# A change to a kernel

A Trainium2 kernel in raw Bass. Each change is traced through the code before it is run; then its result is given, and at the end why.

## The inputs

From the reference program:

~~~python
kernel_name = 'mk_conv_preact_d2_conv_nhwc192_42a537'
~~~

The reference program's inputs, by name, type and shape:

~~~text
x: float32 [4, 32, 32, 192]
L0_conv_W_in: float32 [192, 768]
L0_conv_conv_w: float32 [384, 1, 3, 3]
L0_conv_conv_b: float32 [384]
L0_conv_W_x: float32 [384, 44]
L0_conv_W_dt: float32 [12, 384]
L0_conv_b_dt: float32 [384]
L0_conv_A_log: float32 [384, 16]
L0_conv_D_param: float32 [384]
L0_conv_W_out: float32 [384, 192]
L0_conv_gamma: float32 [384]
L0_conv_beta: float32 [384]
L1_conv_W_in: float32 [192, 384]
L1_conv_b_in: float32 [384]
L1_conv_conv_w: float32 [384, 1, 3, 3]
L1_conv_ln_g: float32 [384]
L1_conv_ln_b: float32 [384]
L1_conv_W_out: float32 [384, 192]
L1_conv_b_out: float32 [192]
~~~

## The kernel

This version passes the check below. Parts that the changes do not touch are left out, as marked.

~~~python
from contextlib import ExitStack
import concourse.bass as bass
from concourse import mybir
F32 = mybir.dt.float32
I32 = mybir.dt.int32
ALU = mybir.AluOpType
ACT = mybir.ActivationFunctionType
AX = mybir.AxisListType
NB, HH, WW, DM = 4, 32, 32, 192
DI, NS, RK = 384, 16, 12
PX = HH * WW
NPOS = NB * PX
P = 128
CT = DI // P
MP, MT = 96, DM // 96
NX = 512
HP, WP = HH + 2, WW + 2
# ... lines 18 to 20 left out
TC = 32
# ... lines 22 to 24 left out
PARTS = ((0, 20), (20, 32))
# ... lines 26 to 34 left out
INNER = {"conv_w0": CT * 9, "conv_w1": CT * 9, "w_x": CT * XD, "a_log": CT * NS, "w_out0": CT * DM, "w_out1": CT * DM,
# ... lines 36 to 38 left out
def unpack(packed, columns):
    parts, at = {}, 0
    for name, n in columns.items():
        tiles = 1 if name in ("ident", "group_avg") else CT if columns is INNER else MT
        part = packed[:, at:at + n]
        parts[name] = part if tiles == 1 or n == tiles else part.rearrange("p (t n) -> p t n", t=tiles)
# ... lines 45 to 52 left out
def wait_carriers(nc, t, spare):
    places = iter(range(spare.shape[-1]))
    def free_place():
        place = next(places)
        return spare[:, place:place + 1]
    one = t.gn_eps[0:1, 0:1]
    return (lambda: nc.vector.memset(free_place(), 0.0),
            lambda: nc.scalar.activation(free_place(), one, ACT.Copy),
            lambda: nc.gpsimd.tensor_tensor(free_place(), one, one, ALU.mult))
def load_normalise_and_convolve(nc, t, sems, d, x, dst, y):
    VEC, TEN = (0, 1), 2
    ORDER = (0, TEN, 1)
    TAPS = [(i, j) for i in range(3) for j in range(3)]
    ROWS = HH // 2
    ITEMS, RING = 2 * CT, 3
    with ExitStack() as ctx:
        sem = lambda what: ctx.enter_context(nc.semaphore(f"c_{what}"))
        sb = lambda what, shape: ctx.enter_context(nc.sbuf_tensor(f"c_{what}", shape, F32))
        psum = lambda what, shape: ctx.enter_context(nc.psum_tensor(f"c_{what}", shape, F32))
        pad = [sb(f"pad{c}", [P, HP, WP]) for c in range(CT)]
        diag = sb("diag", [P, len(TAPS), P])
# ... lines 74 to 76 left out
        ring, conv_ps, group_ps = psum("ring", [P, RING, NX]), psum("conv", [P, 2, ROWS, WW]), psum("group", [MP, MT])
# ... lines 78 to 81 left out
        taps_done, activated = [sem(f"taps_done{c}") for c in VEC], sem("activated")
# ... lines 83 to 85 left out
        cols = lambda half: slice(half * NX, (half + 1) * NX)
# ... lines 87 to 93 left out
        def _(pool):
# ... lines 95 to 100 left out
            for k in range(len(TAPS)):
                pool.tensor_scalar(diag[:, k, :], t.ident[:, :], t.conv_w0[:, TEN, k:k + 1], None, ALU.mult).then_inc(diags, 1)
            pool.tensor_scalar(t.conv_w1, t.conv_w1, GAIN / 4 * (1 - DECAY ** 2), 1.0, ALU.mult, ALU.mult).then_inc(sems.fills, 1)
            pool.tensor_scalar(t.d_skip, t.d_skip, float(NDIR), 1.0, ALU.mult, ALU.mult).then_inc(sems.fills, 1)
            pool.wait_ge(sems.fills, 5)
        @block.tensor
        def _(pe):
# ... lines 108 to 114 left out
            def project(b):
                pe.wait_ge(normed, MT * (b + 1))
                for c in ORDER:
                    for half in range(2):
                        place = item(0, c, half) % RING
                        after(pe, ring_read, item(b, c, half) - RING + 1)
                        for k in range(MT):
                            last = pe.matmul(ring[:, place, :], t.w_in0[:, k, c * P:(c + 1) * P], x[:, k, b, cols(half)],
                                             start=(k == 0), stop=(k == MT - 1))
                        last.then_inc(ring_ready, 1)
            def convolve(b, half):
                if half == 0:
                    pe.wait_ge(ring_read, item(b, TEN, 1) + 1)
                    after(pe, finished, b)
                    if isinstance(b, int) and b == 0:
                        pe.wait_ge(diags, len(TAPS))
                for k, (i, j) in enumerate(TAPS):
                    last = pe.matmul(conv_ps[:, half, :, :], diag[:, k, :],
                                     pad[TEN][:, half * ROWS + i:(half + 1) * ROWS + i, j:j + WW],
                                     start=(k == 0), stop=(k == len(TAPS) - 1))
                last.then_inc(conv_ready, 1)
            def turn(b, ahead):
# ... lines 137 to 139 left out
                convolve(b, 0)
                if ahead is not None:
                    group_variances(ahead)
                convolve(b, 1)
# ... lines 144 to 151 left out
        def _(dve):
# ... lines 153 to 162 left out
            def group_spread(b):
# ... lines 164 to 168 left out
                dve.tensor_tensor(spread[:, :], spread[:, :], spread[:, :], ALU.mult).then_inc(group_steps, 1)
                dve.wait_ge(group_steps, 4 * b + 3)
                dve.tensor_tensor(spread[:, :], spread[:, :], channel[:, :, 1], ALU.add).then_inc(group_steps, 1)
            def group_rstds(b):
# ... lines 173 to 177 left out
                dve.scalar_tensor_tensor(offset[:, :], group_mean[:, :], -1.0, rstd[:, :], ALU.mult, ALU.mult).then_inc(offset_steps, 1)
                for kept, value in ((t.gn_mean, group_mean), (t.gn_rstd, rstd)):
                    dve.tensor_copy(kept[:, :, bass.ds(b, 1)], value[:, :, None])
            def convolve(b, c, taps):
                if taps.start == 0:
                    dve.wait_ge(ring_read, item(b, c, 1) + 1)
                for k in taps:
                    (i, j) = TAPS[k]
                    window, out = pad[c][:, i:i + HH, j:j + WW], dst[:, b, c, :, :]
                    if k:
                        dve.wait_ge(taps_done[c], b * len(TAPS) + k)
                        dve.scalar_tensor_tensor(out, window, t.conv_w0[:, c, k:k + 1], out, ALU.mult, ALU.add
                                                 ).then_inc(taps_done[c], 1)
                    else:
                        dve.tensor_scalar(out, window, t.conv_w0[:, c, k:k + 1], t.conv_b0[:, c:c + 1], ALU.mult, ALU.add
                                          ).then_inc(taps_done[c], 1)
            def turn(b, ahead):
                convolve(b, 0, range(0, 1))
                if ahead is not None:
                    channel_statistics(ahead)
                convolve(b, 0, range(1, 5))
                if ahead is not None:
                    group_spread(ahead)
                convolve(b, 0, range(5, 9))
                convolve(b, 1, range(0, 2))
                if ahead is not None:
                    group_rstds(ahead)
                convolve(b, 1, range(2, 9))
# ... lines 206 to 218 left out
        def _(act):
# ... lines 220 to 232 left out
            def pad_image(b, c):
                for half in range(2):
                    place = item(0, c, half) % RING
                    act.wait_ge(ring_ready, item(b, c, half) + 1)
                    if half == 0:
                        if c == TEN:
                            after(act, conv_ready, 2 * b)
                        else:
                            after(act, taps_done[c], b * len(TAPS))
                    act.activation(pad[c][:, 1 + half * ROWS:1 + (half + 1) * ROWS, 1:1 + WW],
                                   ring[:, place, :].rearrange("p (h w) -> p h w", w=WW), ACT.Copy).then_inc(ring_read, 1)
            def finish(b, c):
                out = dst[:, b, c, :, :]
                if c == TEN:
# ... lines 247 to 250 left out
                else:
                    act.wait_ge(taps_done[c], (b + 1) * len(TAPS))
# ... lines 253 to 259 left out
            def turn(b, ahead):
# ... lines 261 to 265 left out
                finish(b, TEN)
                if ahead is not None:
                    pad_image(ahead, 0)
                    pad_image(ahead, TEN)
# ... lines 270 to 274 left out
            for place, name, loaded in ((t.model_params, "model_params", model_loaded), (t.inner_params, "inner_params", inner_loaded),
                                        (t.w_dt, "w_dt", w_dt_loaded)):
                act.dma_start(place[:, :], d[name]).then_inc(loaded, 16)
# ... lines 278 to 282 left out
            for place, c in enumerate(ORDER):
                act.wait_ge(borders, place + 1)
# ... lines 285 to 291 left out
def selective_scans(nc, t, u, y):
    REST = NS - 1
    with ExitStack() as ctx:
        sem = lambda what: ctx.enter_context(nc.semaphore(f"ssm_{what}"))
        sb = lambda what, shape, dt=F32: ctx.enter_context(nc.sbuf_tensor(f"ssm_{what}", shape, dt))
# ... lines 297 to 329 left out
        def line(v, c, r, k=slice(None)):
# ... lines 331 to 335 left out
        segs = lambda r: slice(r * NB, (r + 1) * NB)
# ... lines 337 to 346 left out
        def inside(part):
            return slice(*PARTS[part])
        def columns(part, r):
            return slice(TC - PARTS[part][1], TC - PARTS[part][0]) if r % 2 else inside(part)
# ... lines 351 to 380 left out
        def _(pool):
            def head(c):
                pool.wait_ge(weighed[0], CT * c + 1)
                pool.wait_ge(saved[0], c + 1)
                pool.tensor_tensor(drive0[:, :, :, 0], carry[:, 0, :, :], ones, ALU.mult).then_inc(driven[0], 1)
                pool.wait_ge(dtu_ready, NDIR * (c + 1))
                for k in range(CT):
                    pool.wait_ge(weighed[0], CT * c + k + 1)
                    here = drive0[:, k, :, 1:1 + TC]
                    pool.tensor_tensor(here, here, dtu[:, k, :, :], ALU.mult).then_inc(driven[0], 1)
            def rest(c, part):
                n_in = length(part)
                def unit(n, p):
                    q = unit_of(c, part, n)
                    pool.wait_ge(weighed[1], q + 3)
                    here = drives[p][:, :, :, 1:1 + n_in]
                    pool.tensor_tensor(here, here, dtu[:, :, :, inside(part)], ALU.mult).then_inc(driven[1], 1)
                    pool.wait_ge(saved[1], q + 1)
                    pool.tensor_tensor(drives[p][:, :, :, 0], carry[:, bass.ds(n, 1), :, :].rearrange("p o k s -> p (o k) s"),
                                       ones, ALU.mult).then_inc(driven[1], 1)
                states(pool, REST, unit)
                unit(REST, 1)
            for k in range(CT):
                b = NB - 1
                pool.tensor_scalar(y[:, b, k, :, :], u[:, b, k, :, :], t.d_skip[:, k:k + 1], 1.0, ALU.mult, ALU.mult
# ... lines 406 to 408 left out
        def _(act):
# ... lines 410 to 432 left out
            def logarithms(i):
                load_tables(EXP_AND_LN)
                act.wait_ge(corrected, i + 1)
                for k in range(CT):
                    here = decay0[:, k, :, 1:1 + TC]
                    act.activation(here, here, ACT.Ln).then_inc(ln_done, 1)
# ... lines 439 to 462 left out
            def rest(c, part):
                n_in = length(part)
                here = slice(1 + PARTS[part][0], 1 + PARTS[part][1])
                def gate(n, p):
                    for k in range(CT):
                        last = act.activation(gates(p, n_in)[:, k, :, :], cum[:, k, :, here], ACT.Tanh, bias=t.half_log_guard[:, :],
                                              scale=a_half[:, k, n:n + 1] if isinstance(n, int) else a_half[:, k, bass.ds(n, 1)])
                    last.then_inc(tanh_done[1], 1)
                def decay(n, p):
                    for k in range(CT):
                        last = act.activation(decays[:, p, k, :, 1:1 + n_in], dt[:, k, :, here], ACT.Exp,
# ... lines 474 to 506 left out
        def _(pe):
# ... lines 508 to 524 left out
            def spread(place, n, first, inner, done):
# ... lines 526 to 528 left out
                pe.matmul(place[:, 0:SEG * size], factor[0:XD, row:row + 1].broadcast_to([XD, P]), xd[:, :, inner],
                          start=True, stop=True).then_inc(done, 1)
            def head(c):
                pe.wait_ge(xd_moved, c + 1)
                after(pe, weighed[0], CT * c)
                spread(ps_b[:, 0, :], 0, 0, slice(0, TC), b_ready[0])
                project_x(c + 1)
                after(pe, hc_ready[0], CT * c)
                spread(ps_c[:, 0, :], 0, NS, slice(0, TC), c_ready[0])
# ... lines 538 to 574 left out
        def _(dve):
            def scan(out, factor, term):
                return dve.tensor_tensor_scan(out, factor, term, 0.0, ALU.mult, ALU.add)
            def add_log(c, k):
                dve.wait_ge(ln_done, CT * c + k + 1)
                dve.scalar_tensor_tensor(dt[:, k, :, 1:1 + TC], pre[:, k, :, :], 0.0, decay0[:, k, :, 1:1 + TC], ALU.max, ALU.add
                                         ).then_inc(log_added, 1)
            def add_correction(c, k):
                here = dt[:, k, :, 1:1 + TC]
                dve.wait_ge(log_added, CT * c + k + 1)
                dve.tensor_tensor(here, here, soft[:, k, :, :], ALU.subtract).then_inc(dt_ready, 1)
            def correct(i):
                dve.wait_ge(rounded, CT * (i + 1))
                for k in range(CT):
                    last = dve.scalar_tensor_tensor(soft[:, k, :, :], decay0[:, k, :, 1:1 + TC], -1.0, soft[:, k, :, :], ALU.add,
                                                    ALU.subtract)
                last.then_inc(corrected, 1)
            def weigh_by_u(c):
                for r in range(NDIR):
                    dve.tensor_tensor(in_order(dtu[:, :, segs(r), :], r), in_order(dt[:, :, segs(r), 1:1 + TC], r), line(u, c, r),
                                      ALU.mult).then_inc(dtu_ready, 1)
            def add_first(c, r):
# ... lines 597 to 600 left out
                place = line(y, c, r)
                dve.tensor_tensor(place, in_order(gate0[:, :, segs(r), :], r), place, ALU.add).then_inc(added, 1)
# ... lines 603 to 606 left out
            def scores(c):
# ... lines 608 to 611 left out
                dve.tensor_tensor(slowest[:, 0, :], a_slow[:, 0, :], min_cum[:, 1, :], ALU.mult).then_inc(score_steps, 1)
                dve.tensor_tensor(slowest[:, 1:3, :], a_slow[:, 1:2, :].broadcast_to([P, 2, CT]), min_cum[:, :, :], ALU.mult
# ... lines 614 to 622 left out
            def weigh_first(c, k):
# ... lines 624 to 626 left out
                dve.scalar_tensor_tensor(drive0[:, k, :, 1:1 + TC], gate0[:, k, :, :], 1.0,
                                         ps_b[:, 0, :].rearrange("p (s w) -> p s w", w=TC), ALU.add, ALU.mult).then_inc(weighed[0], 1)
# ... lines 629 to 632 left out
            def read_first(c, k):
# ... lines 634 to 637 left out
                dve.tensor_tensor(gate0[:, k, :, :], h0[:, k, :, 1:1 + TC], ps_c[:, 0, :].rearrange("p (s w) -> p s w", w=TC), ALU.mult
# ... lines 639 to 667 left out
            def rest(c, part):
                n_in = length(part)
                before = unit_of(c, part, 1)
                def weigh(n, p):
# ... lines 672 to 674 left out
                    dve.scalar_tensor_tensor(drives[p][:, :, :, 1:1 + n_in], gates(p, n_in), 1.0, for_tiles(ps_b[:, p, :], n_in),
                                             ALU.add, ALU.mult).then_inc(weighed[1], 1)
                def scan_and_read(n, p):
# ... lines 678 to 686 left out
                    dve.tensor_tensor(hc(n_in), h[:, :, :, 1:1 + n_in], for_tiles(ps_c[:, p, :], n_in), ALU.mult
# ... lines 688 to 703 left out
                for r in range(NDIR):
                    place = line(y, c, r)[:, :, :, columns(part, r)]
                    if r == NDIR // 2:
                        dve.wait_ge(rest_added, (2 * c + part) * NDIR + r + 1)
                    dve.tensor_tensor(place, in_order(ps_y[:, :, segs(r), inside(part)], r), place, ALU.add).then_inc(rest_added, 1)
            dve.wait_ge(a_exp, 1)
            dve.tensor_scalar(a_half[:, :, :], a_neg[:, :, :], -0.5, None, ALU.mult).then_inc(a_steps, 1)
            dve.memset(seg_mask[:, :], 1.0).then_inc(masked, 1)
            dve.wait_ge(a_steps, 1)
            dve.tensor_scalar(a_neg[:, :, :], a_neg[:, :, :], -1.0, None, ALU.mult).then_inc(a_steps, 1)
# ... lines 714 to 719 left out
            dve.memset(decay0[:, :, :, 0], 0.0).then_inc(setup, 1)
            dve.memset(decays[:, :, :, :, 0], 0.0).then_inc(setup, 1)
            dve.memset(cum[:, :, :, TC], 0.0).then_inc(setup, 1)
            dve.tensor_scalar(half_ident[:, :], t.ident, 0.5, None, ALU.mult).then_inc(setup, 1)
            dve.wait_ge(setup, CT + SETUP)
            dve.wait_ge(a_steps, 5)
            correct(0)
            rows(dve, head, rest)
def gate_mix_and_project(nc, t, sems, d, out, y, u):
    VEC, TEN = (0, 1), 2
    TAPS = [(i, j) for i in range(3) for j in range(3)]
    ROWS = HH // 2
# ... lines 732 to 739 stand in the diff
        sb = lambda what, shape: ctx.enter_context(nc.sbuf_tensor(f"t_{what}", shape, F32))
        psum = lambda what, shape: ctx.enter_context(nc.psum_tensor(f"t_{what}", shape, F32))
        whole_u = u[:, :, :, :, :].rearrange("p b k h w -> p (b k h w)")
        x = whole_u[0:MP, 0:MT * NPOS].rearrange("p (k b n) -> p k b n", k=MT, b=NB)
        turned = whole_u[:, MT * NPOS:MT * NPOS + CT * PX].rearrange("p (k w h) -> p k w h", k=CT, w=WW)
        factor = whole_u[:, MT * NPOS + CT * PX:].rearrange("p (l i) -> p l i", i=WW)
        xz, xn = t.xz, sb("xn", [MP, MT, PX])
        pad = [sb(f"pad{c}", [P, HP, WP]) for c in range(CT)]
        diag = sb("diag", [P, len(TAPS), P])
        square, gate_space = sb("square", [P, CT, NX]), sb("gate", [P, 2 * CT * NX])
        gate = gate_space[:, :].rearrange("p (a k n) -> p a k n", a=2, k=CT)
        sum_y, sum_square, rstd = sb("sum_y", [P, 2, NX]), sb("sum_square", [P, NX]), sb("rstd", [P, 2, NX])
        ema = [sb("ema_w", [P, CT, HH, WW]), sb("ema_h", [P, CT, WW, HH])]
# ... lines 753 to 759 left out
        conv_ps = psum("conv_ps", [P, 2, ROWS, WW])
# ... lines 761 to 773 left out
        taps_done = [sem(f"taps_done{c}") for c in VEC]
# ... lines 775 to 780 left out
        cols = lambda half: slice(half * NX, (half + 1) * NX)
        rows = lambda half: slice(half * ROWS, (half + 1) * ROWS)
        part = lambda b, half, k=slice(None): y[:, b, k, rows(half), :]
# ... lines 784 to 787 left out
        end_var = {0: [out_banks[:, m, :] for m in range(MT)], LAST: [mean_ps[:, :], var_ps[:, :]]}
        end_square = lambda half, k: ema[0][:, k, rows(half), :].rearrange("p h w -> p (h w)")
        end_rstd = [ema[1][:, 0, rows(half), :].rearrange("p h w -> p (h w)") for half in range(2)]
        last_out = [out_ps, conv_ps[0:MP, :, :, :].rearrange("p a h w -> p a (h w)")]
        FINAL = 2 * NB
        def gate_n(j, half):
            return 2 * j + half
        def final_n(b, half):
            return FINAL + 2 * b + half
        def z_item(j, half, c):
            return (ITEMS * j if j < 2 else 2 * ITEMS * j - ITEMS) + half * CT + c
        def pad_item(i, c, half):
            return 2 * ITEMS * i + (2 * ITEMS if i < LAST else ITEMS) + 2 * c + half
        def pixel_item(c, axis, bank):
            return pad_item(LAST, CT, 0) + 4 * ON_PE.index(c) + 2 * axis + bank
        def gate_p(j, half):
            return (4 * j - 4 if j > 1 else 2 * j) + half
# ... lines 805 to 812 stand in the diff
            eng.tensor_tensor(y[:, b, k, :, :], y[:, b, k, :, :], ema[1][:, k, :, :].rearrange("p w h -> p h w"), ALU.add
                              ).then_inc(mixed_columns[k], 1)
        @block.sync
        def _(sp):
            for b in range(NB):
                sp.dma_start(x[:, :, b, :], d["x"].rearrange("(k p) (b n) -> p k b n", p=MP, b=NB)[:, :, b, :]
                             ).then_inc(sems.x_again[b], 16)
            for b in range(NB):
                sp.wait_ge(out_read, 2 * final_p(b, 1) + 2)
                sp.dma_start(out.rearrange("(k p) (b n) -> p k b n", p=MP, b=NB)[:, :, b, :], x[:, :, b, :]
                             ).then_inc(sems.out_done, 16)
            sp.wait_ge(sems.out_done, 16 * NB)
        @block.gpsimd
        def _(pool):
            def sums_of_tiles(n):
                j, half = n // 2, n % 2
                after(pool, mean_ready, n - 1 if n > 3 else 0)
                done, here = 2 * (n - 2), sum_y[:, half, :]
                pool.tensor_tensor(here, line(j, half, 0), line(j, half, 1), ALU.add).then_inc(sum_y_done, 1)
                pool.wait_ge(sum_y_done, done + 1)
                pool.tensor_tensor(here, here, line(j, half, 2), ALU.add).then_inc(sum_y_done, 1)
            def sums_of_squares(n):
                after(pool, var_ready, n if n > 2 else 0)
                done = 2 * (n - 2)
                pool.wait_ge(squared, n - 1)
                pool.tensor_tensor(sum_square[:, :], square[:, 0, :], square[:, 1, :], ALU.add).then_inc(sum_square_done, 1)
                pool.wait_ge(sum_square_done, done + 1)
                pool.tensor_tensor(sum_square[:, :], sum_square[:, :], square[:, 2, :], ALU.add).then_inc(sum_square_done, 1)
# ... lines 841 to 848 left out
            for k in range(len(TAPS)):
                pool.tensor_scalar(diag[:, k, :], t.ident, t.conv_w1[:, TEN, k:k + 1], 1.0, ALU.mult, ALU.mult).then_inc(diags, 1)
# ... lines 851 to 855 left out
            for b in range(LAST):
                mix_columns(pool, b, TEN)
        @block.scalar
        def _(act):
# ... lines 860 to 873 left out
            def reciprocal_std(n, place, variance):
                act.wait_ge(var_ready, n + 1)
                act.activation(place, variance, ACT.Ln, bias=eps).then_inc(log_done, 1)
                act.wait_ge(log_done, n + 1)
                act.activation(place, place, ACT.Exp, scale=-0.5).then_inc(rstd_ready, 1)
# ... lines 879 to 881 left out
            def rstd_of_final(b, half):
                n = final_n(b, half)
# ... lines 884 to 911 left out
            def pad_tile(i, c):
                for half in range(2):
                    item = pad_item(i, c, half)
                    act.wait_ge(ring_ready, item + 1)
                    if c == TEN:
                        after(act, conv_ready, 2 * i)
                    else:
                        after(act, taps_done[c], len(TAPS) * i)
                    act.activation(pad[c][:, 1 + half * ROWS:1 + (half + 1) * ROWS, 1:1 + WW],
                                   ring[:, item % 2, :].rearrange("p (h w) -> p h w", w=WW), ACT.Identity,
                                   bias=t.b_in1[:, c:c + 1]).then_inc(ring_read, 1)
                if c != TEN:
                    act.wait_ge(ring_read, pad_item(i, c, 1) + 1)
                    act.activation(y[:, i, c, :, :], pad[c][:, 0:HH, 0:WW], ACT.Copy, scale=t.conv_w1[:, c, 0:1]
                                   ).then_inc(taps_done[c], 1)
            def turned_free(i):
                after(act, ema_steps[1], ema_done(i) - CT - 1 if i else 0)
            def finish_conv(i, half):
                act.wait_ge(conv_ready, 2 * i + half + 1)
                turned_free(i)
                act.activation(y[:, i, TEN, rows(half), :], conv_ps[:, half, :, :], ACT.Copy).then_inc(conv_read, 1)
                act.activation(turned[:, TEN, :, rows(half)].rearrange("p w h -> p h w"), conv_ps[:, half, :, :], ACT.Copy
                               ).then_inc(conv_read, 1)
            def exchange(i, c):
                act.wait_ge(taps_done[c], len(TAPS) * (i + 1))
                turned_free(i)
                act.activation(turned[:, c, :, :].rearrange("p w h -> p h w"), y[:, i, c, :, :], ACT.Copy
                               ).then_inc(turned_ready, 1)
            def first_turn():
# ... lines 941 to 965 left out
                pad_tile(0, TEN)
# ... lines 967 to 971 left out
                exchange(0, 0)
# ... lines 973 to 978 left out
                exchange(0, 1)
            def turn(i):
# ... lines 981 to 987 left out
                squares(b, 0, final_n(b, 0))
                rstd_of_final(b, 0)
                finish_conv(i, 1)
                squares(b, 1, final_n(b, 1))
                rstd_of_final(b, 1)
                exchange(i, 0)
                group_rstds(j)
                load_tables(SILU)
                exchange(i, 1)
            def copy_by_pixel(c):
                for axis in range(2):
                    for bank in range(2):
                        item = pixel_item(c, axis, bank)
                        act.wait_ge(ring_ready, item + 1)
                        after(act, along_h, ON_PE.index(c))
                        act.activation(by_pixel[:, axis, 4 * bank:4 * bank + 4, :].rearrange("p q c -> p (q c)"), ring[:, item % 2, :], ACT.Copy
                                       ).then_inc(ring_read, 1)
            def copy_along_w(c):
                act.wait_ge(along_w, ON_PE.index(c) + 1)
                act.activation(y[:, LAST, c, :, :], conv_ps[:, :, :, :].rearrange("p a h w -> p (a h) w"), ACT.Copy).then_inc(w_copied, 1)
            def last_turn():
                i, b = LAST, NB - 2
                load_tables(EXP_AND_LN)
                for c in range(CT):
                    pad_tile(i, c)
                for half in range(2):
                    finish_conv(i, half)
                act.wait_ge(gated, CT * 2 * NB)
                copy_by_pixel(TEN)
                exchange(i, 0)
# ... lines 1018 to 1027 stand in the diff
            for i in range(1, LAST):
                turn(i)
            last_turn()
        @block.tensor
        def _(pe):
            def mean_of_sums(n):
                pe.wait_ge(sum_y_done, 2 * (n - 2) + 2)
                after(pe, centred, n - 2)
                pe.matmul(mean_ps[:, :], avg, sum_y[:, n % 2, :], start=True, stop=True).then_inc(mean_ready, 1)
            def variance_of_sums(n):
                pe.wait_ge(sum_square_done, 2 * (n - 2) + 2)
                after(pe, log_done, n if n > 2 else 0)
                pe.matmul(var_ps[:, :], avg, sum_square[:, :], start=True, stop=True).then_inc(var_ready, 1)
            def mean_of_tiles(b, half):
                n = final_n(b, half)
                if half == 0:
                    for c in range(CT):
                        pe.wait_ge(mixed_columns[c], b + 1)
                pe.wait_ge(centred, n - 2)
                for k in range(CT):
                    last = pe.matmul(mean_ps[:, :], avg, part(b, half, k), start=(k == 0), stop=(k == CT - 1))
                last.then_inc(mean_ready, 1)
            def variance_of_tiles(b, half):
                n = final_n(b, half)
                pe.wait_ge(squared, n - 1)
                pe.wait_ge(log_done, n)
                for k in range(CT):
                    last = pe.matmul(var_ps[:, :], avg, square[:, k, :], start=(k == 0), stop=(k == CT - 1))
                last.then_inc(var_ready, 1)
            def mean_of_end(b, half):
                for place, k in enumerate((TEN, 0, 1)):
                    if b == LAST:
                        pe.wait_ge(mixed_columns[k], NB)
                    last = pe.matmul(end_mean[half], avg, part(b, half, k), start=(place == 0), stop=(place == CT - 1))
                last.then_inc(mean_ready, 1)
            def variance_of_end(end, b, half):
                for k in range(CT):
                    pe.wait_ge(squared_tiles, CT * (2 * end + half) + k + 1)
                    last = pe.matmul(end_var[b][half], avg, end_square(half, k), start=(k == 0), stop=(k == CT - 1))
                last.then_inc(var_ready, 1)
            def z(j, half, tiles):
                after(pe, xz_ready, MT * j)
                for c in tiles:
                    item = z_item(j, half, c)
                    after(pe, ring_read, item - 1)
                    for k in range(MT):
# ... lines 1074 to 1086 left out
            def project_final(b, half):
                pe.wait_ge(gammas, CT)
                pe.wait_ge(centred, final_n(b, half) - 1)
# ... lines 1090 to 1106 left out
            def convolve(i, half):
                if half == 0:
                    pe.wait_ge(ring_read, pad_item(i, TEN, 1) + 1)
                    pe.wait_ge(group_log, i + 1)
                    after(pe, conv_read, 4 * i)
                    if i == 0:
                        pe.wait_ge(diags, len(TAPS))
                for k, (di, dj) in enumerate(TAPS):
                    last = pe.matmul(conv_ps[:, half, :, :], diag[:, k, :],
                                     pad[TEN][:, half * ROWS + di:(half + 1) * ROWS + di, dj:dj + WW],
                                     start=(k == 0), stop=(k == len(TAPS) - 1))
                last.then_inc(conv_ready, 1)
# ... lines 1119 to 1124 left out
            def turn_to_pixels(c):
                if c == TEN:
                    pe.wait_ge(conv_read, 4 * NB)
                else:
                    pe.wait_ge(turned_ready, len(VEC) * LAST + VEC.index(c) + 1)
                for axis in range(2):
                    for bank in range(2):
                        item = pixel_item(c, axis, bank)
                        pe.wait_ge(ring_read, item - 1)
                        for q in range(4):
                            at = 4 * (4 * bank + q)
                            chunk = (turned[:, c, at:at + 4, :] if axis else y[:, LAST, c, at:at + 4, :]).rearrange("p l i -> p (l i)")
                            last = pe.transpose(ring[:, item % 2, q * P:(q + 1) * P], chunk, t.ident)
                        last.then_inc(ring_ready, 1)
            def mix_along(c, axis):
                at = ON_PE.index(c)
                pe.wait_ge(ring_read, pixel_item(c, axis, 1) + 1)
                pe.wait_ge(kernel_steps, 5)
                if axis:
                    pe.wait_ge(w_copied, at + 1)
                elif at:
                    pe.wait_ge(mixed_columns[ON_PE[at - 1]], NB)
                else:
                    pe.wait_ge(conv_read, 4 * NB)
                for q in range(BLOCKS):
                    last = pe.matmul(conv_bank[q // 4][:, (q % 4) * P:(q % 4 + 1) * P], by_pixel[:, axis, q, :], kernels[:, axis, :],
                                     start=True, stop=True)
                last.then_inc(along_h if axis else along_w, 1)
            def first_turn():
# ... lines 1154 to 1178 left out
                project_local(0, TEN)
                project_gate(1, 1)
                mean_of_sums(5)
                convolve(0, 0)
                variance_of_sums(5)
                mean_of_sums(6)
                convolve(0, 1)
# ... lines 1186 to 1190 left out
            def turn(i):
# ... lines 1192 to 1197 left out
                project_local(i, TEN)
                project_gate(j, 1)
                convolve(i, 0)
                mean_of_tiles(b, 0)
                convolve(i, 1)
                mean_of_tiles(b, 1)
                variance_of_tiles(b, 0)
                project_final(b, 0)
                group_means(j)
                variance_of_tiles(b, 1)
                project_final(b, 1)
                group_variances(j)
            def last_turn():
                i, b = LAST, NB - 2
                for c in range(CT):
# ... lines 1213 to 1219 stand in the diff
                for half in range(2):
# ... lines 1221 to 1226 stand in the diff
                pe.wait_ge(out_read, 2 * final_p(i, 0))
                for half in range(2):
                    pe.wait_ge(centred_tiles, CT * (4 if half else 3))
                    for m in range(MT):
                        for k in range(CT):
                            last = pe.matmul(last_out[half][:, m, :], t.w_out1[:, k, m * MP:(m + 1) * MP], part(i, half, k),
                                             start=(k == 0), stop=(k == CT - 1))
                    last.then_inc(projected, 1)
                    variance_of_end(1, i, half)
            first_turn()
            for i in range(1, LAST):
                turn(i)
            last_turn()
        @block.vector
        def _(dve):
            def normalise_for_z(b):
                dve.wait_ge(sems.x_again[b], 16)
                dve.wait_ge(ring_ready, z_item(b, 0, 0) if b < 2 else z_item(b - 1, 1, 2) + 1)
                for k in range(MT):
                    dve.tensor_scalar(xz[:, k, :], x[:, k, b, :], t.gn_mean[:, k, b:b + 1], t.gn_rstd[:, k, b:b + 1],
                                      ALU.subtract, ALU.mult).then_inc(xz_ready, 1)
            def centre(b, half, n):
                dve.wait_ge(mean_ready, n + 1)
                dve.tensor_tensor(lines(b, half), lines(b, half), mean_ps[:, None, :].broadcast_to([P, CT, NX]), ALU.subtract
                                  ).then_inc(centred, 1)
            def centre_end(b, half, n):
                dve.wait_ge(mean_ready, n + 1)
                for k in range(CT):
                    here = line(b, half, k)
                    dve.tensor_tensor(here, here, end_mean[half], ALU.subtract).then_inc(centred_tiles, 1)
            def gate_norm_scale(j, half, factors):
                n = gate_n(j, half)
                dve.wait_ge(rstd_ready, n + 1)
                for k in range(CT):
                    here = line(j, half, k)
                    dve.scalar_tensor_tensor(here, here, t.gamma0[:, k:k + 1], factors, ALU.mult, ALU.mult).then_inc(scaled, 1)
# ... lines 1263 to 1266 left out
            def centre_gate(n):
                centre(n // 2, n % 2, n)
            def apply_gate(j, half):
                n = gate_n(j, half)
                for k in range(CT):
                    here = line(j, half, k)
# ... lines 1273 to 1277 left out
                    dve.scalar_tensor_tensor(here, here, t.beta0[:, k:k + 1], gate[:, half, k, :], ALU.add, ALU.mult).then_inc(gated, 1)
            def residual_gate(j, half):
                p = gate_p(j, half)
                here = x[:, :, j, cols(half)]
                dve.wait_ge(sems.x_again[j], 16)
                dve.wait_ge(projected, p + 1)
                dve.tensor_tensor(here, out_ps, here, ALU.add).then_inc(out_read, 2)
# ... lines 1285 to 1291 left out
            def residual_final(b, half, factors=None, product=out_ps):
                n, p = final_n(b, half), final_p(b, half)
# ... lines 1294 to 1296 left out
                dve.tensor_tensor(product, product, factors[0:MP, None, :].broadcast_to([MP, MT, NX]), ALU.mult).then_inc(weighed, 1)
                dve.wait_ge(weighed, n - FINAL + 1)
                for m in range(MT):
                    here = x[:, m, b, cols(half)]
                    dve.scalar_tensor_tensor(here, product[:, m, :], shift[:, m:m + 1], here, ALU.add, ALU.add).then_inc(out_read, 1)
            def group_spread(i):
# ... lines 1303 to 1307 left out
                dve.tensor_tensor(spread[:, :], spread[:, :], spread[:, :], ALU.mult).then_inc(group_steps, 1)
                dve.wait_ge(group_steps, 4 * i + 3)
                dve.tensor_tensor(spread[:, :], spread[:, :], channel[:, :, 1], ALU.add).then_inc(group_steps, 1)
            def normalise_for_local(i):
                dve.wait_ge(group_rstd_ready, i + 1)
                after(dve, ring_ready, pad_item(i - 1, TEN, 1) + 1 if i else 0)
                for k in range(MT):
                    dve.tensor_scalar(xn[:, k, :], x[:, k, i, :], group_mean[:, k:k + 1], group_rstd[:, k:k + 1],
                                      ALU.subtract, ALU.mult).then_inc(xn_ready, 1)
            def convolve(i, c, taps):
                for k in taps:
                    di, dj = TAPS[k]
                    window, here = pad[c][:, di:di + HH, dj:dj + WW], y[:, i, c, :, :]
                    dve.wait_ge(taps_done[c], len(TAPS) * i + k)
                    dve.scalar_tensor_tensor(here, window, t.conv_w1[:, c, k:k + 1], here, ALU.mult, ALU.add
                                             ).then_inc(taps_done[c], 1)
            zeros_first = factor.rearrange("p l i -> p (l i)")
            def forward(place, source, count):
                dve.tensor_tensor_scan(place, zeros_first[:, 0:place.shape[-1]], source, 0.0, ALU.mult, ALU.add).then_inc(*count)
            def backward(place, count):
                forward(place[:, ::-1], place[:, ::-1], count)
            def mixing_kernels():
                ends = kernels[:, 1, :].rearrange("p (l i) -> p l i", i=WW)[:, :, WW - 1]
                dve.wait_ge(factors, 2)
                forward(kernels[:, 1, :], t.ident, (kernel_steps, 1))
                dve.wait_ge(kernel_steps, 1)
                dve.tensor_scalar(ends, ends, 1 / (1 - DECAY ** 2), None, ALU.mult).then_inc(kernel_steps, 1)
                dve.wait_ge(kernel_steps, 2)
                backward(kernels[:, 1, :], (kernel_steps, 1))
                dve.wait_ge(kernel_steps, 3)
                dve.scalar_tensor_tensor(kernels[:, 0, :], t.ident, MIX_X, kernels[:, 1, :], ALU.mult, ALU.add).then_inc(kernel_steps, 2)
            def ema_forward(b, axis):
# ... lines 1340 to 1369 stand in the diff
                dve.tensor_tensor(y[:, LAST, c, :, :], conv_ps[:, :, :, :].rearrange("p a h w -> p (a h w)")
                                  .rearrange("p (w h) -> p h w", h=HH), y[:, LAST, c, :, :], ALU.add).then_inc(mixed_columns[c], 1)
            def first_turn():
                for half in range(2):
                    centre_end(0, half, half)
                dve.memset(factor, DECAY).then_inc(factors, 1)
                dve.wait_ge(factors, 1)
                dve.memset(factor[:, :, 0], 0.0).then_inc(factors, 1)
                for half in range(2):
                    scale_end(half)
                apply_gate(0, 0)
                dve.wait_ge(shift_product, 1)
                dve.tensor_tensor(shift[:, :], mean_ps[0:MP, 0:MT], t.b_out1, ALU.add).then_inc(shift_ready, 1)
# ... lines 1383 to 1396 left out
                convolve(0, 0, range(1, 4))
                scale_gate(4)
                residual_gate(1, 0)
                convolve(0, 0, range(4, 7))
                centre_gate(5)
                residual_gate(1, 1)
                convolve(0, 0, range(7, 9))
                normalise_for_z(2)
                convolve(0, 1, range(1, 3))
                scale_gate(5)
                centre_gate(6)
                convolve(0, 1, range(3, 6))
# ... lines 1409 to 1411 left out
                convolve(0, 1, range(6, 9))
                scale_gate(7)
                normalise_for_local(1)
            def turn(i):
                j, b = i + 1, i - 1
                ema_forward(b, 0)
                ema_forward(b, 1)
                apply_gate(j, 0)
                ema_backward(b, 0)
                apply_gate(j, 1)
                ema_backward(b, 1)
                residual_gate(j, 0)
                mix_rows(b)
                for c in VEC:
                    mix_columns(dve, b, c)
                residual_gate(j, 1)
                convolve(i, 0, range(1, 5))
                centre(b, 0, final_n(b, 0))
                convolve(i, 0, range(5, 9))
                centre(b, 1, final_n(b, 1))
                convolve(i, 1, range(1, 4))
                if j < LAST:
# ... lines 1434 to 1436 left out
                convolve(i, 1, range(4, 9))
                residual_final(b, 1)
                normalise_for_local(j)
            def last_turn():
                i, b = LAST, NB - 2
                for axis in range(2):
                    ema_forward(b, axis)
                convolve(i, 0, range(1, 9))
                for axis in range(2):
                    ema_backward(b, axis)
                mix_rows(b)
                for c in VEC:
# ... lines 1449 to 1469 stand in the diff
                    residual_final(i, half, end_rstd[half], last_out[half])
            first_turn()
            for i in range(1, LAST):
                turn(i)
            last_turn()
def build(nc, d, out):
    with ExitStack() as ctx:
        sb = lambda name, shape, dt=F32: ctx.enter_context(nc.sbuf_tensor(name, shape, dt))
        sem = lambda name: ctx.enter_context(nc.semaphore(name))
        sems = Names()
        sems.x_in = [sem(f"x_in{b}") for b in range(NB)]
        sems.x_again = [sem(f"x_again{b}") for b in range(NB)]
# ... lines 1482 to 1497 left out
        u = sb("u", [P, NB, CT, HH, WW])
        y = sb("y", [P, NB, CT, HH, WW])
# ... lines 1500 to 1510 left out
def kernel(**inputs):
# ... lines 1512 to 1517 left out
    def pack(columns, rows):
# ... lines 1519 to 1521 left out
        return np.ascontiguousarray(np.concatenate(parts, axis=1))
# ... lines 1523 to 1531 left out
    return np.ascontiguousarray(r.results[0]["out"].T).reshape(NB, HH, WW, DM)
~~~

## The check

Each version is built for the chip and then run in the instruction-level simulator with its race detector on. The run must end, and the outputs must be finite and agree with the reference within bounds. A version can fail by a data race, a semaphore race, a deadlock, NaN or inf, wrong values, a read of memory that it has not written, or a refusal by the build. The simulator fills memory that was never written with NaN and refuses most reads of bytes that still belong to an earlier tile. The race detector takes semaphore waits and drains, with what follows from them, as order. Queue order serves between TensorE's matmuls and transposes, except in the row-tile case below; on another engine it does not order a compute instruction's write after an earlier compute instruction's read, whatever the distance. It also counts as data races, when nothing orders them, two engines on one PSUM bank and 32-partition quadrant, reads included; two matmuls from different row tiles of one tiling mode into one bank and quadrant; and two Pool instructions in which different Q7 cores both read or both write the same 16 partitions, the cores being counted from each operand's start partition. A wait on an engine's compute instruction covers its earlier compute instructions. Most reads of SBUF or PSUM bytes last written under another tensor's name are refused, padding included.

## Change 1, to the kernel above

~~~diff
--- before.py
+++ after.py
@@ -732,8 +732,7 @@
     ITEMS = 2 * CT
     LAST = NB - 1
     BLOCKS = PX // P
-    ON_PE = (TEN, 0)
-    ON_DVE = tuple(c for c in range(CT) if c not in ON_PE)
+    ON_PE = (TEN, 0, 1)
     MIX_X = (1 + GAIN / 2) / (GAIN / 4 * (1 - DECAY ** 2))
     with ExitStack() as ctx:
         sem = lambda what: ctx.enter_context(nc.semaphore(f"t_{what}"))
@@ -805,8 +804,7 @@
         def final_p(b, half):
             return 4 * b + (6 if b < NB - 2 else 4 if b == NB - 2 else 2) + half
         def ema_done(b):
-            return (2 * CT + 1) * min(b, LAST) + (2 * len(ON_DVE) + 1 if b > LAST else 0)
-        tiles_of = lambda b: ON_DVE if b == LAST else tuple(range(CT))
+            return (2 * CT + 1) * b
         def mix_columns(eng, b, k):
             eng.wait_ge(mixed_rows, b + 1)
             eng.wait_ge(ema_steps[1], ema_done(b + 1))
@@ -1018,10 +1016,12 @@
                 copy_along_w(TEN)
                 copy_by_pixel(0)
                 copy_along_w(0)
-                exchange(i, 1)
                 for half in range(2):
                     squares(b, half, final_n(b, half))
                     rstd_of_final(b, half)
+                exchange(i, 1)
+                copy_by_pixel(1)
+                copy_along_w(1)
                 squares_of_end(1, i)
                 rstds_of_end(i, final_n)
             first_turn()
@@ -1213,7 +1213,7 @@
                     project_local(i, c)
                 for half in range(2):
                     convolve(i, half)
-                for c in ON_PE:
+                for c in ON_PE[:2]:
                     turn_to_pixels(c)
                     mix_along(c, 0)
                     mix_along(c, 1)
@@ -1221,6 +1221,9 @@
                     mean_of_tiles(b, half)
                     variance_of_tiles(b, half)
                     project_final(b, half)
+                turn_to_pixels(ON_PE[2])
+                mix_along(ON_PE[2], 0)
+                mix_along(ON_PE[2], 1)
                 for half in range(2):
                     mean_of_end(i, half)
                 pe.wait_ge(log_done, final_n(i, 0))
@@ -1340,30 +1343,26 @@
                 if axis == 0:
                     dve.wait_ge(conv_read, 4 * (b + 1))
                     for c in VEC:
-                        if c in tiles_of(b):
-                            dve.wait_ge(taps_done[c], len(TAPS) * (b + 1))
+                        dve.wait_ge(taps_done[c], len(TAPS) * (b + 1))
                 else:
                     dve.wait_ge(turned_ready, len(VEC) * (b + 1))
-                    for k in tiles_of(b):
+                    for k in range(CT):
                         after(dve, mixed_columns[k], b)
-                for k in tiles_of(b):
+                for k in range(CT):
                     source = y[:, b, k, :, :] if axis == 0 else turned[:, k, :, :]
                     forward(ema[axis][:, k, :, :].rearrange("p l i -> p (l i)"), source.rearrange("p l i -> p (l i)"), (ema_steps[axis], 1))
             def ema_backward(b, axis):
-                tiles = tiles_of(b)
-                done = ema_done(b) + len(tiles)
+                done = ema_done(b) + CT
                 dve.wait_ge(ema_steps[axis], done)
-                last = ema[axis][:, tiles[0]:tiles[-1] + 1, :, WW - 1]
+                last = ema[axis][:, :, :, WW - 1]
                 dve.tensor_scalar(last, last, 1 / (1 - DECAY ** 2), None, ALU.mult).then_inc(ema_steps[axis], 1)
                 dve.wait_ge(ema_steps[axis], done + 1)
-                for k in tiles:
+                for k in range(CT):
                     backward(ema[axis][:, k, :, :].rearrange("p l i -> p (l i)"), (ema_steps[axis], 1))
             def mix_rows(b):
                 dve.wait_ge(ema_steps[0], ema_done(b + 1))
-                tiles = tiles_of(b)
-                ks = slice(tiles[0], tiles[-1] + 1)
-                here = y[:, b, ks, :, :].rearrange("p k h w -> p (k h w)")
-                dve.scalar_tensor_tensor(here, here, MIX_X, ema[0][:, ks, :, :].rearrange("p k h w -> p (k h w)"), ALU.mult, ALU.add
+                here = y[:, b, :, :, :].rearrange("p k h w -> p (k h w)")
+                dve.scalar_tensor_tensor(here, here, MIX_X, ema[0][:, :, :, :].rearrange("p k h w -> p (k h w)"), ALU.mult, ALU.add
                                          ).then_inc(mixed_rows, 1)
             def add_along_h(c):
                 dve.wait_ge(along_h, ON_PE.index(c) + 1)
@@ -1449,21 +1448,15 @@
                     mix_columns(dve, b, c)
                 convolve(i, 1, range(1, 3))
                 add_along_h(ON_PE[0])
-                convolve(i, 1, range(3, 7))
+                convolve(i, 1, range(3, 5))
                 centre(b, 0, final_n(b, 0))
+                convolve(i, 1, range(5, 7))
+                add_along_h(ON_PE[1])
+                centre(b, 1, final_n(b, 1))
                 convolve(i, 1, range(7, 9))
-                for c in ON_PE[1:]:
-                    add_along_h(c)
-                ema_forward(i, 0)
-                centre(b, 1, final_n(b, 1))
-                ema_forward(i, 1)
                 residual_final(b, 0)
-                for axis in range(2):
-                    ema_backward(i, axis)
                 residual_final(b, 1)
-                mix_rows(i)
-                for c in ON_DVE:
-                    mix_columns(dve, i, c)
+                add_along_h(ON_PE[2])
                 for half in range(2):
                     centre_end(i, half, final_n(i, half))
                 for half in range(2):
~~~

### Trace

1. Hunks in order.
- `ON_PE = (TEN, 0, 1)`, with `ON_DVE` gone: indices of `pixel_item`, `mix_along`, `copy_by_pixel`, `add_along_h`.
- `ema_done(b)` becomes `7 * b`; `tiles_of` is gone.
- ACT `last_turn`: `exchange(i, 1)` moves behind the squares and rstds of batch 2, followed by `copy_by_pixel(1)` and `copy_along_w(1)`.
- PE `last_turn`: the first loop takes `ON_PE[:2]`; tile 1 gets `turn_to_pixels` and two `mix_along` calls after batch 2's final projections.
- DVE `ema_forward`, `ema_backward`, `mix_rows`: always three tiles.
- DVE `last_turn`: batch 3's ema, row mix and column mix go; the taps are regrouped; `add_along_h` is called three times.

2. Counts of `ema_steps`. Each batch adds 3 forward, 1 scaling and 3 backward steps per axis, which is 7. Batches 0, 1, 2 end at 7, 14, 21. `mix_columns` waits for `ema_done(b + 1)`, at most 21. `turned_free(3)` waits for 21 - 3 - 1 = 17, batch 2's three forward scans of `turned`. No printed wait needs more than 21. `mixed_rows` ends at 3 and its printed reader asks at most 3. The removed block takes its own waits with it.

3. Ring numbers. `ITEMS` is 6, so `pad_item(3, 3, 0)` = 36 + 6 + 6 = 48. TEN has 48..51, tile 0 has 52..55, tile 1 has 56..59. Item 56 waits `ring_read` 55, so item 54, the last user of slot 0, has been read. Item 59 waits 58, which covers item 57. `copy_by_pixel(1)` waits `ring_ready` 57 to 60 in turn. `mix_along(1, 0)` waits `ring_read` 58 and `mix_along(1, 1)` waits 60. Old and new numbers are contiguous.

4. Are the sources of the new transposes complete? PE waits `turned_ready` 2·3 + 1 + 1 = 8. ACT raises it with `exchange(3, 0)` (7) and `exchange(3, 1)` (8). The latter waits `taps_done[1]` 36, all nine taps of the fourth image. That orders both `y[:, LAST, 1]` and `turned[:, 1]` before PE. The write of `turned` itself is behind `ema_steps[1]` 17. Closed.

5. Reuse of `by_pixel`. `copy_by_pixel(1)` waits `along_h` 2, the matmuls of tile 0 on axis 1. Matmuls complete in program order by the Trainium skill's TensorE page, so the axis 0 reads are finished too. `gated` was already waited for ahead of the first such copy.

6. Reuse of `conv_ps` inside the mix. `mix_along(1, 0)` has `at` = 2 and waits `mixed_columns[0]` 4, raised by `add_along_h(0)` after mixes of batches 0..2 gave 3. It follows tile 0's DVE read. `copy_along_w(1)` waits `along_w` 3 and raises `w_copied` to 3; `mix_along(1, 1)` waits 3 before overwriting the banks. `add_along_h(1)` waits `along_h` 3, which carries ACT's write of `y[:, LAST, 1]` with it, and brings `mixed_columns[1]` to 4. ACT's write of `y` also follows the transposes' reads through `along_w`, and its own exchange read through `turned_ready`.

7. Could the new queue orders form a cycle? PE finishes tiles TEN and 0, needing `add_along_h(TEN)` on DVE and copies on ACT, all placed early. PE's `mean_of_tiles(2, 0)` (n = 12) feeds DVE's `centre(2, 0)`, which sits behind taps 3 and 4 only. ACT squares and PE takes the variance at `squared` 11. DVE then runs taps 5, 6, `add_along_h(0)`, and `centre(2, 1)`. PE's mean for n = 13 asks `centred` 11, which is met by the first centring; its variance asks `squared` 12. DVE continues to taps 7, 8 and `residual_final(2, 0)`, which needs ACT's rstd of half 0, issued ahead of `exchange(3, 1)`. That exchange needs taps that stand before both residuals on DVE. PE's tile 1 work therefore waits on nothing behind it, and DVE reaches `add_along_h(1)` last. No cycle appears in the printed waits.

8. `mean_of_end(3, half)` waits `mixed_columns` of TEN, 0 and 1 at 4, so its reads of `y` follow `add_along_h`. But its first matmul waits only for TEN. Which bank is `end_mean[0]`? If it lay in `conv_ps`, that write would follow `mix_along(1, 1)` with no wait for DVE's `add_along_h(1)`, a race. Before the change, `squared` 12 covered the previous add, because `centre(b, 1)` followed it; that cover does not extend to tile 1. If it lies in `ring`, the wait of `ring_read` 60 has freed both slots. The line that defines `end_mean` is left out, so this stays undecided; no printed line places it in `conv_ps`.

9. Later users. `last_out[1]` is `conv_ps`, written after `centred_tiles` 12, which DVE raises after `add_along_h(1)`. `end_square` uses `ema[0]`, and `squared_tiles` work follows `centre_end` by its role, although the body of `squares_of_end` is left out. `end_rstd` uses `ema[1][:, 0]`, last read by DVE's `mix_columns` for batch 2; Pool reads only tile TEN there. `mean_ps` as `end_var[LAST][0]` is written after `log_done` 14 and after both centrings of batch 2, which `squared` 12 implies.

10. Arithmetic. Tile 1 now takes the same kernels as tiles TEN and 0: axis 0 adds `MIX_X` times the identity to the smoothing, axis 1 smooths along columns. The DVE form scaled `y` by `MIX_X`, added the row ema and then the column ema, the same sum. In `ema_backward`, `[:, :, :, WW - 1]` equals the old full slice for three tiles. `kernels` is ready under `kernel_steps` 5 and stays unchanged.

11. Operand legality: transposes, copies and adds have the forms already used with another tile index; nothing is allocated and no Pool operand reaches PSUM.

12. Weighing: every printed count and handover closes. The riskiest new access is the second overwrite of `conv_ps` in tile 1's mix, closed by `pe.wait_ge(w_copied, at + 1)` and, before it, `pe.wait_ge(mixed_columns[ON_PE[at - 1]], NB)`. The remaining doubt is the unseen bank of `end_mean` in step 8, which would give a data race. On the printed lines a pass is forecast, with that doubt kept in the number.

Verdict before the run: it passes the check (chance of passing: 57 in 100).

### Result

The version failed with a data race.

~~~text
PsumBankConflict: PSUM bank conflict (core 0): DVE READ(t_conv_ps) and the earlier PE WRITE(t_conv_ps) both use PSUM bank 6, partitions 0-31, and nothing orders them: the earlier instruction is PE instruction #701 and engine DVE is only synchronized with PE instructions through #700.
Prior Instruction I-3541 :  PE Matmult wait:S[t_mixed_columns2]>=4 out=[dt.float32@t_conv_ps_set:[[1024, 128], [1, 512]]] in=[dt.float32@y_set+11264:[[12288, 128], [1, 512]], dt.float32@avg_inner_set:[[128, 128], [1, 128]]] start_tensor_calc=True stop_tensor_calc=False tile_size=(128, 128) tile_position=(0, 0) 
Current Instruction I-4115 : DVE TensorTensor wait:S[t_along_h]>=3 out=[dt.float32@y_set+10240:[[12288, 128], [1, 1024]]] in=[dt.float32@t_conv_ps_set:[[1024, 128], [1, 32], [32, 32]], dt.float32@y_set+10240:[[12288, 128], [1, 1024]]] op=AluOpType.add  update:S[t_mixed_columns1]++1
~~~

## Trying a fix

Step 8 found this fault: the run places `end_mean[0]` in `t_conv_ps` bank 6. PE #701 waits only `mixed_columns2` at 4, while `add_along_h(1)` still reads there. A repair must make PE await `mixed_columns1` at 4 before both halves' means.

~~~diff
--- before.py
+++ after.py
@@ -1225,4 +1225,5 @@
                 mix_along(ON_PE[2], 0)
                 mix_along(ON_PE[2], 1)
+                pe.wait_ge(mixed_columns[ON_PE[2]], NB)
                 for half in range(2):
                     mean_of_end(i, half)
~~~

The new wait puts `add_along_h(1)`, the last printed DVE reader of `conv_ps`, before the first matmul of `mean_of_end`. Three column mixes and this add give exactly 4. The add needs only `along_h` 3, raised just ahead of the wait, and everything before it on DVE needs earlier PE work, so no cycle forms. A fault hidden behind the stop, in the final squares or projections, remains possible but unlikely. Chance of passing: 88 in 100.

The patched version passed the check.

The pass confirms that the new wait in `last_turn` cures the fault; the patched version was not run on a chip. It adds no excess order: the first mean overwrites a bank that `add_along_h(1)` reads, and the change is kept whole. The wait inside `mean_of_end` for tile 1 becomes redundant; waiting there ahead of the first matmul would also serve. The forecast's "the last printed DVE reader of `conv_ps`" is false: `residual_final(i, half, end_rstd[half], last_out[half])` reads it later through `last_out[1]`. The forecast that no cycle forms rests partly on left-out lines, among them the body of `squares` and the waits of `residual_final`; the pass bears it out.

## Why change 1 failed

A matmul group's first matmul already writes to the bank, so it must itself be ordered behind the last reader of the bank and 32-partition quadrant that it writes. `mean_of_end` waited for tile 1's add only at its third matmul. Half 1 was covered, because it follows the first group on PE.

The same `(TEN, 0, 1)` order was safe in the passing kernel. There `add_along_h(0)` preceded `centre(b, 1, ...)` on DVE, and PE waited for `squared` 12 behind that centring. The body of `squares` is left out, but the printed wait for `centred` 12 in `project_final(b, 1)` gives the same order.

A chip can be harmed (not run): the Trainium skill's PSUM page says that a read colliding with a TensorE write raises an error and mostly returns wrong data, and an early overwrite also destroys what `add_along_h(1)` has yet to read in that bank.

The trace in hindsight. Step 8 found the exact fault and then set it aside with "no printed line places it in `conv_ps`". Step 12's "every printed count and handover closes" overstates, since that handover was still open. It also names the wrong access as the riskiest: the overwrite that failed is the first matmul of `mean_of_end`, not the second overwrite in tile 1's mix.

The printed lines did not settle the bank, because the definition of `end_mean` is left out. Step 8 nevertheless had the decisive point: the cover by `squared` 12 does not reach the third add, which now comes after both residuals on DVE. That lost cover, with the late wait for tile 1, should have weighed more against a pass. The recounts in steps 2, 3 and 6 hold, and the patched version needed no change to any of them.

To carry over. When a change adds one more producer and reader pair on a PSUM buffer at the end of a chain, check that the first matmul of the next group to write that bank is ordered behind the new last reader, by its own wait or by what earlier waits on PE already imply; a wait at a later matmul of the group comes too late.
